# A change to a kernel

A Trainium2 kernel in raw Bass. Each change is traced through the code before it is run; then its result is given, and at the end why.

## The inputs

The reference program's inputs, by name, type and shape:

~~~text
L0_attn_x: float32 [8, 512, 128]
L0_attn_wavelengths: float32 [128]
L0_attn_phase_bias: float32 [128]
L0_attn_Wq: float32 [128, 128]
L0_attn_bq: float32 [128]
L0_attn_Wk: float32 [128, 128]
L0_attn_bk: float32 [128]
L0_attn_Wv: float32 [128, 128]
L0_attn_bv: float32 [128]
L0_attn_Wo: float32 [128, 128]
L0_attn_bo: float32 [128]
L0_ffn_gate_w: float32 [8, 128]
L0_ffn_expert_w: float32 [8, 128, 128]
L1_attn_W_in: float32 [128, 512]
L1_attn_K_conv: float32 [4, 1, 256]
L1_attn_b_conv: float32 [256]
L1_attn_W_x: float32 [128, 96]
L1_attn_W_dt: float32 [64, 256]
L1_attn_b_dt: float32 [256]
L1_attn_A_log: float32 [256, 16]
L1_attn_D: float32 [256]
L1_attn_W_out: float32 [256, 128]
L1_attn_b_out: float32 [128]
L1_ffn_sim_matrix: float32 [128, 16]
L1_ffn_gates: float32 [16]
L1_ffn_q_proj: float32 [16, 128, 64]
L1_ffn_k_proj: float32 [16, 128, 64]
L1_ffn_v_proj: float32 [16, 128, 64]
L1_ffn_o_proj: float32 [16, 64, 128]
~~~

## The kernel

This version passes the check below. Parts that the changes do not touch are left out, as marked.

~~~python
from contextlib import ExitStack
import math
import numpy as np
import concourse.bass as bass
from concourse import mybir
F32 = mybir.dt.float32
BF16 = mybir.dt.bfloat16
ALU = mybir.AluOpType
ACT = mybir.ActivationFunctionType
AX = mybir.AxisListType.X
P = 128
NB = 8
L = 512
NT = L // P
E1 = 8
E2 = 16
HD = 64
NS = 16
DI = 256
NH = DI // P
DR = 64
W3 = 96
EPS = 1e-5
TINY = 1e-24
LOW = -3.0e38
ROUND = 1.5 * 2.0 ** 23
TURN = float(np.nextafter(np.float32(2 * math.pi), np.float32(0)))
HEAD = 64
LEAD = 3
RING = 4
def seen(count):
    return count + HEAD
PAIRS = E2 // 2
UNIT = E2 + PAIRS
AHEAD = 2
def experts_at(r, b):
    base = 2 * NB * E1 + r * NB * UNIT
    return base + (b * UNIT - PAIRS if b else 0)
def pairs_at(r, b):
    return experts_at(r, b + 1) + (E2 if b < NB - 1 else 0)
def clock_of(i):
    return i if i < E2 else i + PAIRS if i < UNIT * NB - PAIRS else i + UNIT
def unit_at(u):
    b, e = divmod(u, UNIT)
    if e < E2:
        return u - (PAIRS if b else 0) if 0 <= b < NB else None
    return (u - PAIRS if b < NB else u - UNIT) if 1 <= b <= NB else None
CLOCK = range(-UNIT, UNIT * (NB + 1) + 8)
SLOTS = 8
LOOK = 5
def expert_before(r, m):
    r, m = divmod(r * NB * E2 + m - SLOTS, NB * E2)
    return experts_at(r, m // E2) + m % E2 + 1
def due(gens, u):
    for steps, start, at in gens:
        if u - start in at:
            next(steps)
def by_clock(front, front_at, back, back_at):
    return [(back(b), UNIT * b, back_at) for b in range(NB)] + [(front(b), UNIT * (b - 1), front_at) for b in range(NB)]
GROUP = 4
GT = GROUP * NT
FFN = NB * E1
HALF = GROUP * E1
FFN_CLOCK = range(-HALF, FFN + 4)
def ffn_clock(front, front_at, *more):
    return [(front(G), HALF * (G - 1), front_at) for G in range(NB // GROUP)] + list(more)
def ln_at(g):
    return g - NB * (1 if g < 2 * NB else 2)
UNITS = NH * NS
ALL = NB * UNITS
ON_POOL = (2, 5, 8, 11, 14)
HRING = 8
DRING = 6
FRONT7 = {"xT": -8, "rows": -6, "conv0": -4, "dlt": 0, "bcT": 2, "conv1": 8, "z0": 12, "z1": 16, "res0": 20, "res1": 22}
OUT7 = 6
SCAN_CLOCK = range(-UNITS - 14, ALL + 12)
def on_pool(k):
    return k % UNITS // NH in ON_POOL
def products(k, pool):
    return sum(on_pool(i) == pool for i in range(k))
def states_on_dve(s):
    return s - states_on_pool(s)
def states_on_pool(s):
    return sum(i % NS in ON_POOL for i in range(s))
def sum_at(k):
    return max(k + (6 if on_pool(k) else 3), k // UNITS * UNITS + 7)
SUM_ORDER = sorted(range(ALL), key=lambda k: (sum_at(k), k))
SUM_RANK = {k: i + 1 for i, k in enumerate(SUM_ORDER)}
TURNS = sorted([(UNITS * (b - 1) + at, name, b) for b in range(NB) for name, at in FRONT7.items()]
               + [(UNITS * (b + 1) + OUT7, "out", b) for b in range(NB)])
BEFORE7 = {TURNS[i + 1][1:]: TURNS[i][1:] for i in range(len(TURNS) - 1)}
IN7 = {turn[1:]: i + 1 for i, turn in enumerate(t for t in TURNS if t[1] not in ("xT", "out"))}
def sums_of(b, h):
    return max(SUM_RANK[b * UNITS + NH * s + h] for s in range(NS))
def on_clock(front, front_at, back=None, back_at=()):
    return ([(back(b), UNITS * (b + 1), back_at) for b in range(NB)] if back else []) + [(front(b), UNITS * (b - 1), front_at) for b in range(NB)]
def step(steps, slot, at):
    if slot in at:
        next(steps, None)
def finish(steps):
    for _ in steps:
        pass
def overlapped(front, main):
    finish(front(0, 0))
    for b in range(NB):
        main(b, b % 2, front(b + 1, 1 - b % 2) if b + 1 < NB else iter(()))
class Chain:
    def __init__(self, eng, sem):
        self.eng, self.sem, self.done = eng, sem, 0
    def link(self, instruction):
        instruction.then_inc(self.sem, 1)
        self.done += 1
        self.eng.wait_ge(self.sem, self.done)
def macaron(nc, x, wl, phase, WqT, bq, WkT, bk, Wv, bv, WoT, bo, gateT, expT, W_in, K_conv, b_conv, W_x,
            W_dt, b_dt, A_log, D, W_out, b_out, sim, gates, wqkv, wo2, out):
    with ExitStack() as ctx:
        def sb(name, shape, dt=F32):
            return ctx.enter_context(nc.sbuf_tensor(name, shape, dt))
        progress = []
        def sem(name):
            s = ctx.enter_context(nc.semaphore(name))
            progress.append(s)
            return s
        def plain(name):
            return ctx.enter_context(nc.semaphore(name))
        xs = sb("xs", [P, NB * L])
        ident = sb("ident", [P, P])
        identb = sb("identb", [P, P], BF16)
# ... lines 129 to 131 left out
        pick32 = sb("pick32", [W3, 32])
# ... lines 133 to 151 left out
        wx_sb = sb("wx_sb", [P, DR + 2 * NS])
# ... lines 153 to 162 left out
        A = sb("A", [P, NH, NS])
# ... lines 164 to 174 left out
        w3 = sb("w3", [P, NT, W3], BF16)
# ... lines 176 to 183 left out
        both = sb("both", [P, 16, L])
# ... lines 185 to 188 left out
        PT = both[:, 12:16, :]
# ... lines 190 to 202 left out
        xpad = sb("xpad", [P, L + 4])
# ... lines 204 to 208 left out
        dlt = sb("dlt", [DR + 1, L])
        az = sb("az", [P, L])
        ez = sb("ez", [P, L])
        lz = sb("lz", [P, L])
        dt_ = [sb(f"dt{i}", [P, NH, L]) for i in range(2)]
        du = [sb(f"du{i}", [P, NH, L]) for i in range(2)]
        bc_f = sb("bc_f", [P, NT, 32])
        bc_r = sb("bc_r", [P, NT, 32])
        bc3 = sb("bc3", [P, NT, W3], BF16)
        bcT3 = [sb(f"bcT3{i}", [W3, L], BF16) for i in range(2)]
        Bs = prob + prT
        dB = [both[:, i, :] for i in range(DRING)]
        hc = [both[:, DRING + i, :] for i in range(HRING)]
        yg = both[:, DRING + HRING:16, :]
        wide = [t[:, h, :] for t in dt_ + du for h in range(NH)]
        w_rows = nc.dram_tensor("w_rows", [2 * NB, E2, L], F32).ap()
        rows_sb = [t[0:E2, :] for t in (th, thr)]
        bc_dram = nc.dram_tensor("bc_dram", [NB, 2 * NS, L], F32).ap()
        bc_rows = xnT[0][0:2 * NS, :]
# ... lines 228 to 234 left out
        bank = [ctx.enter_context(nc.psum_tensor(f"bank{i}", [P, L], F32)) for i in range(8)]
# ... lines 236 to 269 left out
        ex_in = sem("ex_in")
        ex_out = sem("ex_out")
        qk_ps, turn_used, frac_made, feat_made, v_ps, v_made, s_ps, p_made = (
            sem(n) for n in ("qk_ps", "turn_used", "frac_made", "feat_made", "v_ps", "v_made", "s_ps", "p_made"))
        qkv_sb, qkT_ps, qkT_sb, sc_ps, nmax_made, prob_made, pT_ps, pT_sb, at_ps, at_sb = (
            sem(n) for n in ("qkv_sb", "qkT_ps", "qkT_sb", "sc_ps", "nmax_made", "prob_made", "pT_ps", "pT_sb", "at_ps", "at_sb"))
        nmr_made, bank7_ps, rows_read, dlt_sb, g_made, th_made, thr_made, u_made, Du_done, ez_made, ln_made, dt_made, gates_made, bc3_made, \
            bcT_sb, C_ps, dA_made, dB_made, h_made, hc_dve, hc_pool, hc_used, yg_made = (
                sem(n) for n in ("nmr_made", "bank7_ps", "rows_read", "dlt_sb", "g_made", "th_made", "thr_made", "u_made", "Du_done", "ez_made",
                                 "ln_made", "dt_made", "gates_made", "bc3_made", "bcT_sb", "C_ps",
                                 "dA_made", "dB_made", "h_made", "hc_dve", "hc_pool", "hc_used", "yg_made"))
        loads = [
            (wq_sb[:], WqT), (wk_sb[:], WkT), (wv_sb[:], Wv), (wo_sb[:], WoT),
            (cols[:, 0:1], wl.unsqueeze(1)), (cols[:, 1:2], phase.unsqueeze(1)), (cols[:, 2:3], bq.unsqueeze(1)),
            (cols[:, 3:4], bk.unsqueeze(1)), (cols[:, 4:5], bv.unsqueeze(1)),
            (bo_row[:], bo.unsqueeze(0).to_broadcast([P, P])),
# ... lines 286 to 295 left out
        LOADED = 16 * len(loads)
        xr = x.rearrange("b (j p) c -> b p j c", p=P)
        outr = out.rearrange("b (j p) c -> b p j c", p=P)
        def tile(b, j):
            return xs[:, bass.ds(b * L + j * P, P)]
        def seq(b):
            return xs[:, bass.ds(b * L, L)]
        def layer_end(eng, layer):
            eng.drain().then_inc(layer_done, 1)
            eng.wait_ge(layer_done, 4 * (layer + 1))
        block = ctx.enter_context(nc.Block())
        @block.sync
        def _(sp):
            def load_x(b):
                sp.dma_start(xs[:, b * L:(b + 1) * L].rearrange("p (j c) -> p j c", j=NT), xr[b]).then_inc(x_in[b // GROUP], 16)
# ... lines 311 to 321 left out
            def store(b):
                sp.wait_ge(acc_used, seen(5 * NB + b + 1))
                sp.dma_start(outr[b], xs[:, b * L:(b + 1) * L].rearrange("p (j c) -> p j c", j=NT)).then_inc(stored, 16)
            def rows_to_dram(r, b):
                sp.wait_ge(rows_made, seen(r * NB + b + 1))
                sp.dma_start(w_rows[r * NB + b], rows_sb[b % 2]).then_inc(rows_out, 16)
            def widen(r, m):
                n = r * NB * E2 + m
                c, e = divmod(m, E2)
                if e == 0:
                    sp.wait_ge(rows_out, 16 * (r * NB + c + 1))
                if n >= SLOTS:
                    sp.wait_ge(xe_made, seen(expert_before(r, m)))
                sp.dma_start(wide[n % SLOTS], w_rows[r * NB + c, e:e + 1, :].to_broadcast([P, L])).then_inc(wide_in[n % SLOTS], 16)
            def bc_to_dram(b):
                sp.wait_ge(dlt_sb, seen(2 * (b + 1)))
                sp.dma_start(bc_dram[b], bc_rows).then_inc(bc_out, 16)
            def widen_B(s):
                b, e = divmod(s, NS)
                if e == 0:
                    sp.wait_ge(bc_out, 16 * (b + 1))
                if s >= RING:
                    sp.wait_ge(dB_made, seen(NH * (s + 1 - RING)))
                sp.dma_start(Bs[s % RING][:], bc_dram[b, e:e + 1, :].to_broadcast([P, L])).then_inc(B_in[s % RING], 16)
            def widen_C(s):
                b, e = divmod(s, NS)
                n = states_on_pool(s)
                if n >= 2:
                    sp.wait_ge(hc_pool, seen(NH * (n - 1)))
                sp.dma_start(Cs[n % 2], bc_dram[b, NS + e:NS + e + 1, :].to_broadcast([P, L])).then_inc(C_in[n % 2], 16)
            def scan():
                for U in SCAN_CLOCK:
                    if (U - 2) % UNITS == 0 and 0 <= (U - 2) // UNITS + 1 < NB:
                        bc_to_dram((U - 2) // UNITS + 1)
                    if U % 2 and 0 <= (U + 9) // 2 < NB * NS:
                        widen_B((U + 9) // 2)
                    if U % 2 == 0 and 0 <= (U + 6) // 2 < NB * NS and (U + 6) // 2 % NS in ON_POOL:
                        widen_C((U + 6) // 2)
            for r in range(2):
                if r:
# ... lines 362 to 374 left out
        def _(pool):
# ... lines 376 to 387 left out
            def rest_of_constants():
                chain.link(pool.memset(ones[:], 1.0))
                chain.link(pool.memset(causal[:], 0.0))
                chain.link(pool.affine_select(out=causal[:], in_=causal[:], compare_op=ALU.is_ge, fill=LOW, base=0,
                                              pattern=[[-1, P]], channel_multiplier=1))
                chain.link(pool.iota(rev[:], pattern=[[0, NT], [-1, E2]], base=E2, channel_multiplier=0,
                                     allow_small_or_imprecise_dtypes=True))
                for m in (xpad[:, 0:1], xpad[:, L + 1:L + 4], w3[:], bc3[:]):
                    chain.link(pool.memset(m, 0.0))
                chain.link(pool.memset(ones3[:], 1.0))
                chain.link(pool.memset(dlt[DR:DR + 1, :], 1.0))
                pool.memset(vext[:, :, P:P + 2], 1.0).then_inc(set_pool, 1)
                pool.wait_ge(w_in, LOADED)
                pool.tensor_copy(taps.rearrange("p a c -> p (a c)").rearrange("p (k c) -> p k c", c=P),
# ... lines 402 to 406 left out
            def group_rstd(r, G):
                pool.wait_ge(gvar_made, seen(r * 2 + G + 1))
                pool.tensor_tensor(grstd[:], gve[:], half_neg[:, 0:GT], ALU.pow).then_inc(grstd_made, 1)
            def rstd_of(g):
                pool.wait_ge(ln_var, seen(ln_at(g) + 1))
                pool.tensor_tensor(rstd[:], ve[:], half_neg[:, 0:NT], ALU.pow).then_inc(ln_rstd, 1)
            def invn_of(n):
                pool.wait_ge(nsq_made, seen(n + 1))
                pool.tensor_tensor(invn[:], nsq[:], half_neg[:, 0:NT], ALU.pow).then_inc(invn_made, 1)
            def norms(layer):
                for b in range(NB):
                    rstd_of(layer * NB + b)
                    if layer in (3, 5):
                        invn_of((layer // 4) * NB + b)
            def scan(layer):
                def front(b):
                    pool.wait_ge(xn_made, seen(NT * (layer * NB + b)))
                    rstd_of(layer * NB + b)
                    yield
                    for h in range(NH):
                        pool.wait_ge(dt_made, seen(NH * b + h + 1))
                        pool.wait_ge(u_made, seen(NH * b + h + 1))
                        pool.tensor_tensor(du[b % 2][:, h, :], dt_[b % 2][:, h, :], u2[b % 2][:, h, :], ALU.mult).then_inc(gates_made, 1)
                        yield
                def dB_of(k):
                    b, s, h = k // UNITS, k // NH, k % NH
                    if k % UNITS < NH:
                        pool.wait_ge(gates_made, seen(NH * b + h + 1))
                    pool.wait_ge(B_in[s % RING], 16 * (s // RING + 1))
                    if k >= DRING:
                        pool.wait_ge(h_made, seen(k + 1 - DRING))
                    pool.tensor_tensor(dB[k % DRING], du[b % 2][:, h, :], Bs[s % RING][:], ALU.mult).then_inc(dB_made, 1)
                def times_C(k):
                    n = states_on_pool(k // NH)
                    pool.wait_ge(C_in[n % 2], 16 * (n // 2 + 1))
                    pool.wait_ge(h_made, seen(k + 1))
                    if k >= HRING:
                        pool.wait_ge(hc_used, seen(SUM_RANK[k - HRING]))
                    pool.tensor_tensor(hc[k % HRING], hs[k % HRING][:], Cs[n % 2], ALU.mult).then_inc(hc_pool, 1)
                steps = on_clock(front, (-12, 17, 21))
                for U in SCAN_CLOCK:
                    if 0 <= U + 3 < ALL:
                        dB_of(U + 3)
                    for k in (U - 4, U - 3):
                        if 0 <= k < ALL and on_pool(k) and U == k + 3 + k % NH:
                            times_C(k)
                    due(steps, U)
# ... lines 454 to 480 left out
        def _(act):
            act.preload_act_table_set("exp_and_others")
            def xT_copy(g, par, reader=None, count=None, ps=0):
                act.wait_ge(xT_ps, seen(g + 1))
                if reader is not None:
                    act.wait_ge(reader, seen(count))
                act.activation(xnT[par][:], bank[ps][:], ACT.Copy).then_inc(xT_sb, 1)
            def ffn(layer, r):
                def front(G):
                    def normed(s):
                        g = layer * NB + GROUP * G + s
                        act.wait_ge(gnmr_made, seen(2 * r + G + 1))
                        act.wait_ge(xT_ps, seen(g - 1))
                        for j in range(NT):
                            k = NT * s + j
                            act.activation((xn_odd if s % 2 else xn)[:, j, :], tile(GROUP * G + s, j), ACT.Identity,
                                           bias=gnmr[:, k:k + 1], scale=grstd[:, k:k + 1]).then_inc(xn_made, 1)
                    def turned(s):
                        b = GROUP * G + s
                        act.wait_ge(xT_ps, seen(layer * NB + b + 1))
                        act.activation(gxT[b], bank[0][:], ACT.Copy).then_inc(xT_sb, 1)
# ... lines 502 to 523 left out
                def prep():
                    act.wait_ge(w_in, LOADED)
                    act.activation(sig[:], sig[:], ACT.Exp, scale=-1.0).then_inc(set_act, 1)
                    act.activation(A[:], A[:], ACT.Exp).then_inc(set_act, 1)
                    act.wait_ge(set_pe, 1)
                    act.activation(wvo[:], bank[0][:, 0:P], ACT.Copy).then_inc(set_act, 1)
                    yield
                    act.wait_ge(set_pe, 4)
                    for k in range(2):
                        act.activation(tap_rows[k][:], bank[4 + k][:], ACT.Copy).then_inc(set_act, 1)
                    yield
# ... lines 535 to 538 left out
                def front(b, par):
                    xT_copy(layer * NB + b, par, v_ps, b - 1)
                    yield
                    act.wait_ge(s_ps, seen(NT * b))
                    for k in range(4):
                        act.wait_ge(frac_made, seen(4 * b + k + 1))
                        act.activation(feat[:, k, :], frac[:, k, :], ACT.Sin, scale=TURN).then_inc(feat_made, 1)
                    yield
                def main(b, par, ahead):
                    act.wait_ge(acc_ps, seen(b))
                    for k in range(NT):
                        act.wait_ge(s_ps, seen(NT * b + k + 1))
                        act.activation(PT[:, k, :], bank[2 + k % 2][:], ACT.Exp, scale=1.0 / math.sqrt(P)).then_inc(p_made, 1)
                        step(ahead, k, (0,))
                    finish(ahead)
# ... lines 554 to 592 left out
                def qkv_copies(b):
                    act.wait_ge(xe_used, seen(experts_at(r, b) + E2))
                    for h in range(2):
                        qkv = bank[4 + h][:, 0:2 * 3 * HD].rearrange("p (j c) -> p j c", j=2)
                        act.activation(qk_sb[:, 2 * h:2 * h + 2, :], qkv[:, :, 0:P], ACT.Copy).then_inc(qkv_sb, 1)
                        for d in range(2):
                            act.activation(v2[:, 2 * h:2 * h + 2, d, :], qkv[:, :, P:3 * HD], ACT.Copy).then_inc(qkv_sb, 1)
# ... lines 600 to 604 left out
            def scan(layer):
                def front(b):
                    g, par = layer * NB + b, b % 2
                    act.wait_ge(nmr_made, seen(b + 1))
                    act.wait_ge(xT_ps, seen(g))
                    for j in range(NT):
                        act.activation(xn[:, j, :], tile(b, j), ACT.Identity, bias=nmr[:, j:j + 1], scale=rstd[:, j:j + 1]).then_inc(xn_made, 1)
                    yield
                    act.wait_ge(xT_ps, seen(g + 1))
                    act.activation(xpad[:, 1:L + 1], bank[7][:], ACT.Copy).then_inc(xT_sb, 1)
                    yield
                    def tanh_u(h):
                        act.wait_ge(bank7_ps, seen(IN7[f"conv{h}", b]))
                        act.activation(th[:], bank[7][:], ACT.Tanh, scale=0.5).then_inc(th_made, 1)
                    if b == 0:
                        act.preload_act_table_set("exp_and_others")
                    tanh_u(0)
                    yield
                    act.wait_ge(bank7_ps, seen(IN7["dlt", b]))
                    act.activation(dlt[0:DR, :], bank[7][0:DR, :], ACT.Copy).then_inc(dlt_sb, 1)
                    if b:
                        act.wait_ge(bc_out, 16 * b)
                    act.activation(bc_rows, bank[7][DR:W3, :], ACT.Copy).then_inc(dlt_sb, 1)
                    yield
                    act.wait_ge(bank7_ps, seen(IN7["bcT", b]))
                    act.activation(bcT3[par][:], bank[7][0:W3, 0:L // 2].bitcast(BF16), ACT.Copy).then_inc(bcT_sb, 1)
                    yield
                    tanh_u(1)
                    yield
                    act.preload_act_table_set("natural_log_exp_and_others")
                    for h in range(NH):
                        n = 2 * (NH * b + h)
                        act.wait_ge(bank7_ps, seen(IN7[f"z{h}", b]))
                        act.activation(az[:], bank[7][:], ACT.Abs).then_inc(ez_made, 1)
                        act.wait_ge(ez_made, seen(n + 1))
                        act.activation(ez[:], az[:], ACT.Exp, scale=-1.0).then_inc(ez_made, 1)
                        yield
                        act.wait_ge(ez_made, seen(n + 2))
                        act.activation(lz[:], ez[:], ACT.Ln, bias=1.0).then_inc(ln_made, 1)
                        yield
                    act.preload_act_table_set("exp_and_others")
                    for h in range(NH):
                        act.wait_ge(bank7_ps, seen(IN7[f"res{h}", b]))
                        act.activation(thr[:], bank[7][:], ACT.Tanh, scale=0.5).then_inc(thr_made, 1)
                        yield
                def decay_of(k):
                    b, s, h = k // UNITS, k // NH % NS, k % NH
                    if s == 0:
                        act.wait_ge(dt_made, seen(NH * b + h + 1))
                    if k >= len(decay):
                        act.wait_ge(h_made, seen(k + 1 - len(decay)))
                    act.activation(decay[k % len(decay)][:], dt_[b % 2][:, h, :], ACT.Exp, scale=A[:, h, s:s + 1]).then_inc(dA_made, 1)
                steps = on_clock(front, (-10, -7, -1, 1, 3, 11, 13, 14, 17, 18, 21, 23))
                for U in SCAN_CLOCK:
                    if 0 <= U + 2 < ALL:
                        decay_of(U + 2)
                    due(steps, U)
            for layer, work in enumerate((lambda: ffn(0, 0), lambda: attention(1), lambda: ffn(2, 1),
                                          lambda: routed(3, 0), lambda: scan(4), lambda: routed(5, 1))):
# ... lines 664 to 666 left out
        def _(pe):
            def xT(g, ps=0):
                pe.wait_ge(xT_sb, seen(g))
                for j in range(NT):
                    pe.wait_ge(xn_made, seen(NT * g + j + 1))
                    m = pe.transpose(bank[ps][:, j * P:(j + 1) * P], xn[:, j, :], ident[:])
                m.then_inc(xT_ps, 1)
            def logits(g, n, par, w, e):
                pe.wait_ge(xT_sb, seen(g + 1))
                pe.wait_ge(wT_sb, seen(n))
                for j in range(NT):
                    m = pe.matmul(bank[1][:, j * e:(j + 1) * e], xnT[par][:, j * P:(j + 1) * P], w[:, 0:e], start=True, stop=True)
                m.then_inc(lg_ps, 1)
# ... lines 680 to 682 left out
                    def turned(s):
                        g = layer * NB + GROUP * G + s
                        pe.wait_ge(xT_sb, seen(g))
                        for j in range(NT):
                            pe.wait_ge(xn_made, seen(NT * g + j + 1))
                            m = pe.transpose(bank[0][:, j * P:(j + 1) * P], (xn_odd if s % 2 else xn)[:, j, :], ident[:])
                        m.then_inc(xT_ps, 1)
                    def scored(s):
                        b = GROUP * G + s
                        pe.wait_ge(xT_sb, seen(layer * NB + b + 1))
                        for j in range(NT):
                            k = NT * s + j
                            m = pe.matmul(bank[1][:, k * E1:(k + 1) * E1], gxT[b][:, j * P:(j + 1) * P], gate_sb[:], start=True, stop=True)
                        m.then_inc(lg_ps, 1)
# ... lines 697 to 744 left out
                def spread(u):
                    b, e = divmod(u, E1)
                    if e == 0:
                        pe.wait_ge(wT_sb, seen(r * NB + b + 1))
                    if u > 1:
                        pe.wait_ge(xe_made, seen(base + u - 1))
                    pe.matmul(bank[2 + u % 2][:], pick[:, e, :], gwT[b][:], start=True, stop=True).then_inc(bc_ps, 1)
                def unit(u):
                    b, e = divmod(u, E1)
                    pe.wait_ge(xe_made, seen(base + u + 1))
                    if e == 0 and b > 1:
                        pe.wait_ge(acc_used, seen(layer * NB + b - 1))
                    for j in range(NT):
                        m = pe.matmul(bank[7 - b % 2][:, j * P:(j + 1) * P], xe[u % RING][:, j * P:(j + 1) * P], exp_sb[:, e, :],
                                      start=(e == 0 and j == 0), stop=(e == E1 - 1 and j == NT - 1))
                    m.then_inc(xe_used, 1)
# ... lines 761 to 805 left out
            def routed(layer, r):
# ... lines 807 to 830 left out
                    def scores(t):
                        pe.wait_ge(prob_made, seen(NT * n + t))
                        s = bank[6]
                        q = qT[:, t * P:(t + 1) * P]
                        pe.matmul(s[:, t * P:(t + 1) * P], q, kT[:, t * P:(t + 1) * P], start=True, stop=False)
                        m = pe.matmul(s[:, t * P:(t + 1) * P], identb[:], causal[:], start=False, stop=True)
                        if t:
                            m = pe.matmul(s[:, 0:t * P], q, kT[:, 0:t * P], start=True, stop=True)
                        m.then_inc(sc_ps, 1)
                    def turned(t):
                        pe.wait_ge(prob_made, seen(NT * n + t + 1))
                        pe.wait_ge(pT_sb, seen(NT * n + t))
                        for k in range(t + 1):
                            m = pe.transpose(bank[0][:, k * P:(k + 1) * P], prob[t % 2][:, k * P:(k + 1) * P], ident[:])
                        m.then_inc(pT_ps, 1)
                    def attended(t):
                        if t == 0:
                            pe.wait_ge(acc_used, seen(g))
                        pe.wait_ge(pT_sb, seen(NT * n + t + 1))
                        for k in range(t + 1):
                            m = pe.matmul(bank[7][:, t * P:(t + 1) * P], v2[:, k, :, :].rearrange("p a c -> p (a c)"),
                                          prT[t % 2][:, k * P:(k + 1) * P], start=(k == 0), stop=(k == t))
                        m.then_inc(at_ps, 1)
# ... lines 854 to 894 left out
                def spread(c, k):
                    p = c * PAIRS + k
                    if p > 1:
                        q, m = divmod(p - 2, PAIRS)
                        pe.wait_ge(xe_made, seen(pairs_at(r, q) + m + 1))
                    pe.matmul(bank[2 + p % 2][:], pick2[:, k, :, :].rearrange("p a c -> p (a c)"), wT3[c % 3][:], start=True, stop=True).then_inc(bc_ps, 1)
                steps = by_clock(front, (5, 7, 16, 18), back, (18, 20, 23, 26, 28, 29, 30, 31, 32, 33))
                for u in CLOCK:
# ... lines 903 to 909 left out
            def scan(layer):
                def into_bank7(name, b):
                    if (name, b) not in BEFORE7:
                        return
                    last, c = BEFORE7[name, b]
                    h = int(last[-1]) if last[-1] in "01" else 0
                    if last == "xT":
                        pe.wait_ge(xT_sb, seen(layer * NB + c + 1))
                    elif last == "rows":
                        pe.wait_ge(rows_read, seen(c + 1))
                    elif last == "bcT":
                        pe.wait_ge(bcT_sb, seen(c + 1))
                    elif last == "dlt":
                        pe.wait_ge(dlt_sb, seen(2 * (c + 1)))
                    elif last == "out":
                        pe.wait_ge(acc_used, seen(layer * NB + c + 1))
                    else:
                        pe.wait_ge({"conv": u_made, "res": g_made, "z": dt_made}[last[:-1]], seen(NH * c + h + 1))
                def front(b):
                    g, par = layer * NB + b, b % 2
                    into_bank7("xT", b)
                    for j in range(NT):
                        pe.wait_ge(xn_made, seen(NT * g + j + 1))
                        m = pe.transpose(bank[7][:, j * P:(j + 1) * P], xn[:, j, :], ident[:])
                    m.then_inc(xT_ps, 1)
                    yield
                    pe.wait_ge(xT_sb, seen(g + 1))
                    into_bank7("rows", b)
                    for j in range(NT):
                        m = pe.matmul(bank[7][:, j * 32:(j + 1) * 32], xpad[:, 1 + j * P:1 + (j + 1) * P], wx_sb[:, DR:DR + 32], start=True, stop=True)
                    m.then_inc(bank7_ps, 1)
                    yield
                    def conv(h):
                        into_bank7(f"conv{h}", b)
                        pe.matmul(bank[7][:], bias3[:, P + h * P:P + (h + 1) * P], ones3[:], start=True, stop=False)
                        for tap in range(4):
                            m = pe.matmul(bank[7][:], wcv[:, tap, h * P:(h + 1) * P], xpad[:, tap:tap + L], start=False, stop=(tap == 3))
                            if tap == 1:
                                yield
                        m.then_inc(bank7_ps, 1)
                        yield
                    yield from conv(0)
                    into_bank7("dlt", b)
                    pe.matmul(bank[7][0:W3, :], wx_sb[:], xpad[:, 1:L + 1], start=True, stop=True).then_inc(bank7_ps, 1)
                    yield
                    pe.wait_ge(bc3_made, seen(b + 1))
                    into_bank7("bcT", b)
                    rows = bank[7][0:W3, 0:L // 2].bitcast(BF16)
                    for j in range(NT):
                        m = pe.transpose(rows[:, j * P:(j + 1) * P], bc3[:, j, :], identb[:])
                    m.then_inc(bank7_ps, 1)
                    yield
                    yield from conv(1)
                    for h in range(NH):
                        into_bank7(f"z{h}", b)
                        pe.matmul(bank[7][:], wdt_sb[:, h * P:(h + 1) * P], dlt[:], start=True, stop=True).then_inc(bank7_ps, 1)
                        yield
                    for h in range(NH):
                        into_bank7(f"res{h}", b)
                        pe.matmul(bank[7][:], win_sb[:, DI + h * P:DI + (h + 1) * P], xpad[:, 1:L + 1], start=True, stop=True).then_inc(bank7_ps, 1)
                        yield
                def back(b):
                    into_bank7("out", b)
                    pe.matmul(bank[7][:], ones3[:, 0:P], bout3[:], start=True, stop=False)
                    for h in range(NH):
                        pe.wait_ge(yg_made, seen(NH * b + h + 1))
                        for j in range(NT):
                            m = pe.matmul(bank[7][:, j * P:(j + 1) * P], yg[:, h, j * P:(j + 1) * P], wout_sb[:, h, :],
                                          start=False, stop=(h == NH - 1 and j == NT - 1))
                    m.then_inc(acc_ps, 1)
                    yield
                def spread_C(s):
                    d = states_on_dve(s)
                    if s % NS == 0:
                        pe.wait_ge(bcT_sb, seen(s // NS + 1))
                    if d >= 2:
                        pe.wait_ge(hc_dve, seen(NH * (d - 1)))
                    pe.matmul(C_bank[d % 2][:], pick[:, NS + s % NS, :], bcT3[s // NS % 2][:], start=True, stop=True).then_inc(C_ps, 1)
                def skip_u(b, h):
                    pe.wait_ge(u_made, seen(NH * b + h + 1))
                    if b:
                        pe.wait_ge(yg_made, seen(NH * (b - 1) + h + 1))
                    pe.matmul(bank[4 + h][:], Dmat[:, h, :], u2[b % 2][:, h, :], start=True, stop=False).then_inc(Du_done, 1)
                def sum_of(k):
                    pool = on_pool(k)
                    pe.wait_ge(hc_pool if pool else hc_dve, seen(products(k + 1, pool)))
                    pe.matmul(bank[4 + k % NH][:], ident[:], hc[k % HRING], start=False, stop=(SUM_RANK[k] == sums_of(k // UNITS, k % NH))).then_inc(hc_used, 1)
                steps = on_clock(front, (-8, -6, -4, -2, 0, 2, 8, 10, 12, 16, 20, 22), back, (OUT7,))
                for U in SCAN_CLOCK:
                    for h in range(NH):
                        if 0 <= U < ALL and U % UNITS == 5 + h:
                            skip_u(U // UNITS, h)
                    for k in range(max(0, U - 8), min(ALL, U)):
                        if sum_at(k) == U:
# ... lines 1004 to 1012 left out
        def _(dve):
            chain = Chain(dve, chain_dve)
            link = chain.link
            def over(v, e):
                return v.unsqueeze(2).to_broadcast([P, NT, e])
            def over16(v):
                return v.unsqueeze(2).to_broadcast([P, GT, E1])
            dve.wait_ge(set_pool, 2)
            link(dve.tensor_copy(identb[:], ident[:]))
            link(dve.tensor_copy(pick[:], pick32[:].unsqueeze(2).to_broadcast([W3, 32, P])))
            dve.tensor_copy(pick2[:].rearrange("k e a c -> k (e a) c"), pick32[:, 0:E2].unsqueeze(2).to_broadcast([W3, E2, HD])).then_inc(set_dve, 1)
            def norm(g, b, split=False):
                for j in range(NT):
                    last = dve.bn_stats(stats[:, 6 * j:6 * j + 6], tile(b, j))
                link(last)
                if split:
                    yield
                st = stats[:].rearrange("p (j k) -> p j k", k=6)
                dve.tensor_tensor(mv[:, :, 0], st[:, :, 1], st[:, :, 4], ALU.add)
                dve.tensor_tensor(mv[:, :, 1], st[:, :, 2], st[:, :, 5], ALU.add)
                link(dve.tensor_tensor(ve[:], st[:, :, 1], st[:, :, 4], ALU.subtract))
                dve.tensor_scalar(mv[:, :, 0], mv[:, :, 0], 0.5, None, ALU.mult)
                link(dve.scalar_tensor_tensor(ve[:], ve[:], 0.25, ve[:], ALU.mult, ALU.mult))
                link(dve.scalar_tensor_tensor(mv[:, :, 1], mv[:, :, 1], 1.0 / P, ve[:], ALU.mult, ALU.add))
                dve.tensor_scalar(ve[:], mv[:, :, 1], EPS, None, ALU.add).then_inc(ln_var, 1)
                yield
                dve.wait_ge(ln_rstd, seen(ln_at(g) + 1))
                dve.wait_ge(xT_ps, seen(g))
                for j in range(NT):
                    dve.tensor_scalar(xn[:, j, :], tile(b, j), mv[:, j, 0:1], rstd[:, j:j + 1], ALU.subtract, ALU.mult).then_inc(xn_made, 1)
                yield
            def argmax(v, top, onehot, e):
                link(dve.tensor_reduce(top, v, AX, ALU.max))
                link(dve.tensor_tensor(eq[:, :, 0:e], v, over(top, e), ALU.is_equal))
                link(dve.tensor_tensor(pos[:, :, 0:e], eq[:, :, 0:e], rev[:, :, 0:e], ALU.mult))
                link(dve.tensor_reduce(p1[:], pos[:, :, 0:e], AX, ALU.max))
                link(dve.tensor_tensor(onehot, rev[:, :, 0:e], over(p1[:], e), ALU.is_equal))
            def top_two(e):
                argmax(lg[:, :, 0:e], m1[:], oh1[:, :, 0:e], e)
                link(dve.scalar_tensor_tensor(rem[:, :, 0:e], oh1[:, :, 0:e], LOW, lg[:, :, 0:e], ALU.mult, ALU.add))
                yield
                argmax(rem[:, :, 0:e], m2[:], oh2[:, :, 0:e], e)
            def three_parts(v, r, parts, e, done):
                link(dve.tensor_copy(parts[:, :, 0:e], v))
                link(dve.tensor_tensor(r, v, parts[:, :, 0:e], ALU.subtract))
                link(dve.tensor_copy(parts[:, :, 32:32 + e], r))
                link(dve.tensor_tensor(r, r, parts[:, :, 32:32 + e], ALU.subtract))
                dve.tensor_copy(parts[:, :, 64:64 + e], r).then_inc(done, 1)
# ... lines 1061 to 1145 left out
                def residual(b):
                    dve.wait_ge(xe_used, seen(base + E1 * (b + 1)))
                    dve.scalar_tensor_tensor(seq(b), bank[7 - b % 2][:], 0.5, seq(b), ALU.mult, ALU.add).then_inc(acc_used, 1)
# ... lines 1149 to 1179 left out
                def main(b, par, ahead):
                    for _ in range(3):
                        next(ahead, None)
                    dve.wait_ge(acc_ps, seen(b + 1))
                    for h in range(2):
                        pv = bank[(7, 1)[h]][:, 0:2 * (P + 2)].rearrange("p (j c) -> p j c", j=2)
                        link(dve.reciprocal(rden[:, 2 * h:2 * h + 2], pv[:, :, P]))
                    for j in range(NT):
                        o = (j % 2) * (P + 2)
                        m = dve.scalar_tensor_tensor(tile(b, j), bank[(7, 1)[j // 2]][:, o:o + P], rden[:, j:j + 1], tile(b, j), ALU.mult, ALU.add)
                    m.then_inc(acc_used, 1)
                    finish(ahead)
# ... lines 1192 to 1263 left out
            def scan(layer):
                def front(b):
                    g, par = layer * NB + b, b % 2
                    next(norm(g, b))
                    yield
                    dve.wait_ge(ln_rstd, seen(ln_at(g) + 1))
                    dve.wait_ge(xn_made, seen(NT * g))
                    dve.scalar_tensor_tensor(nmr[:], mv[:, :, 0], -1.0, rstd[:], ALU.mult, ALU.mult).then_inc(nmr_made, 1)
                    yield
                    dve.wait_ge(bank7_ps, seen(IN7["rows", b]))
                    dve.tensor_copy(bc_f[:], bank[7][:, 0:NT * 32].rearrange("p (j e) -> p j e", e=32)).then_inc(rows_read, 1)
                    dve.wait_ge(rows_read, seen(b + 1))
                    if b:
                        dve.wait_ge(bcT_sb, seen(b))
                    three_parts(bc_f[:], bc_r[:], bc3, 32, bc3_made)
                    yield
                    def u_of(h):
                        dve.wait_ge(th_made, seen(NH * b + h + 1))
                        if b >= 2:
                            dve.wait_ge(Du_done, seen(NH * (b - 2) + h + 1))
                        dve.scalar_tensor_tensor(u2[par][:, h, :], th[:], 1.0, bank[7][:], ALU.add, ALU.mult).then_inc(u_made, 1)
                    u_of(0)
                    yield
                    u_of(1)
                    yield
                    for h in range(NH):
                        dve.wait_ge(ln_made, seen(NH * b + h + 1))
                        dve.scalar_tensor_tensor(dt_[par][:, h, :], bank[7][:], 0.0, lz[:], ALU.max, ALU.add).then_inc(dt_made, 1)
                        yield
                    for h in range(NH):
                        dve.wait_ge(thr_made, seen(NH * b + h + 1))
                        dve.scalar_tensor_tensor(g2[par][:, h, :], thr[:], 1.0, bank[7][:], ALU.add, ALU.mult).then_inc(g_made, 1)
                        yield
                def back(b):
                    par = b % 2
                    for h in range(NH):
                        dve.wait_ge(hc_used, seen(sums_of(b, h)))
                        if b:
                            dve.wait_ge(acc_ps, seen(NB + b))
                        dve.scalar_tensor_tensor(yg[:, h, :], bank[4 + h][:], 0.25, g2[par][:, h, :], ALU.mult, ALU.mult).then_inc(yg_made, 1)
                        yield
                    dve.wait_ge(acc_ps, seen(NB + b + 1))
                    dve.tensor_tensor(seq(b), seq(b), bank[7][:], ALU.add).then_inc(acc_used, 1)
                    yield
                def times_C(k):
                    dve.wait_ge(h_made, seen(k + 1))
                    d = states_on_dve(k // NH)
                    dve.wait_ge(C_ps, seen(d + 1))
                    if k >= HRING:
                        dve.wait_ge(hc_used, seen(SUM_RANK[k - HRING]))
                    dve.tensor_tensor(hc[k % HRING], hs[k % HRING][:], C_bank[d % 2][:], ALU.mult).then_inc(hc_dve, 1)
                def scan_of(k):
                    dve.wait_ge(dA_made, seen(k + 1))
                    dve.wait_ge(dB_made, seen(k + 1))
                    if k >= HRING:
                        pool = on_pool(k - HRING)
                        dve.wait_ge(hc_pool if pool else hc_dve, seen(products(k - HRING + 1, pool)))
                    dve.tensor_tensor_scan(hs[k % HRING][:], decay[k % len(decay)][:], dB[k % DRING], 0.0, ALU.mult, ALU.add).then_inc(h_made, 1)
                steps = on_clock(front, (-13, -11, -5, 0, 12, 15, 19, 22, 24), back, (4, 5, 8))
                for U in SCAN_CLOCK:
                    if 0 <= U < ALL:
                        scan_of(U)
                    if 0 <= U - 1 < ALL and not on_pool(U - 1):
                        times_C(U - 1)
                    due(steps, U)
# ... lines 1329 to 1332 left out
def kernel(**inputs):
# ... lines 1334 to 1352 left out
    for name, v in laid.items():
        v = _np.ascontiguousarray(v)
        arrays[f"in_{name}_dram"] = v
        args.append(nc.dram_tensor(f"in_{name}_dram", v.shape, _mybir.dt.from_np(v.dtype), kind="ExternalInput").ap())
    args.append(nc.dram_tensor("out_0_dram", (8, 512, 128), _mybir.dt.float32, kind="ExternalOutput").ap())
# ... lines 1358 to 1361 left out
~~~

## The check

Each version is built for the chip and then run in the instruction-level simulator with its race detector on. The run must end, and the outputs must be finite and agree with the reference within bounds. A version can fail by a data race, a semaphore race, a deadlock, NaN or inf, wrong values, a read of memory that it has not written, or a refusal by the build. The simulator fills memory that was never written with NaN and refuses most reads of bytes that still belong to an earlier tile.

## Change 1, to the kernel above

~~~diff
--- before.py
+++ after.py
@@ -71,8 +71,8 @@
 ON_POOL = (2, 5, 8, 11, 14)
 HRING = 8
 DRING = 6
-FRONT7 = {"xT": -8, "rows": -6, "conv0": -4, "dlt": 0, "bcT": 2, "conv1": 8, "z0": 12, "z1": 16, "res0": 20, "res1": 22}
-OUT7 = 6
+FRONT7 = {"xT": -6, "conv0": -4, "dlt": 1, "conv1": 9, "z0": 14, "z1": 18, "res0": 22, "res1": 24}
+OUT7 = 7
 SCAN_CLOCK = range(-UNITS - 14, ALL + 12)
 def on_pool(k):
     return k % UNITS // NH in ON_POOL
@@ -212,9 +212,7 @@
         lz = sb("lz", [P, L])
         dt_ = [sb(f"dt{i}", [P, NH, L]) for i in range(2)]
         du = [sb(f"du{i}", [P, NH, L]) for i in range(2)]
-        bc_f = sb("bc_f", [P, NT, 32])
-        bc_r = sb("bc_r", [P, NT, 32])
-        bc3 = sb("bc3", [P, NT, W3], BF16)
+        less = sb("less", [64, 32], BF16)
         bcT3 = [sb(f"bcT3{i}", [W3, L], BF16) for i in range(2)]
         Bs = prob + prT
         dB = [both[:, i, :] for i in range(DRING)]
@@ -273,10 +271,10 @@
             sem(n) for n in ("qk_ps", "turn_used", "frac_made", "feat_made", "v_ps", "v_made", "s_ps", "p_made"))
         qkv_sb, qkT_ps, qkT_sb, sc_ps, nmax_made, prob_made, pT_ps, pT_sb, at_ps, at_sb = (
             sem(n) for n in ("qkv_sb", "qkT_ps", "qkT_sb", "sc_ps", "nmax_made", "prob_made", "pT_ps", "pT_sb", "at_ps", "at_sb"))
-        nmr_made, bank7_ps, rows_read, dlt_sb, g_made, th_made, thr_made, u_made, Du_done, ez_made, ln_made, dt_made, gates_made, bc3_made, \
+        nmr_made, bank7_ps, part_ps, dlt_sb, g_made, th_made, thr_made, u_made, Du_done, ez_made, ln_made, dt_made, gates_made, \
             bcT_sb, C_ps, dA_made, dB_made, h_made, hc_dve, hc_pool, hc_used, yg_made = (
-                sem(n) for n in ("nmr_made", "bank7_ps", "rows_read", "dlt_sb", "g_made", "th_made", "thr_made", "u_made", "Du_done", "ez_made",
-                                 "ln_made", "dt_made", "gates_made", "bc3_made", "bcT_sb", "C_ps",
+                sem(n) for n in ("nmr_made", "bank7_ps", "part_ps", "dlt_sb", "g_made", "th_made", "thr_made", "u_made", "Du_done", "ez_made",
+                                 "ln_made", "dt_made", "gates_made", "bcT_sb", "C_ps",
                                  "dA_made", "dB_made", "h_made", "hc_dve", "hc_pool", "hc_used", "yg_made"))
         loads = [
             (wq_sb[:], WqT), (wk_sb[:], WkT), (wv_sb[:], Wv), (wo_sb[:], WoT),
@@ -351,8 +349,8 @@
                 sp.dma_start(Cs[n % 2], bc_dram[b, NS + e:NS + e + 1, :].to_broadcast([P, L])).then_inc(C_in[n % 2], 16)
             def scan():
                 for U in SCAN_CLOCK:
-                    if (U - 2) % UNITS == 0 and 0 <= (U - 2) // UNITS + 1 < NB:
-                        bc_to_dram((U - 2) // UNITS + 1)
+                    if (U - 4) % UNITS == 0 and 0 <= (U - 4) // UNITS + 1 < NB:
+                        bc_to_dram((U - 4) // UNITS + 1)
                     if U % 2 and 0 <= (U + 9) // 2 < NB * NS:
                         widen_B((U + 9) // 2)
                     if U % 2 == 0 and 0 <= (U + 6) // 2 < NB * NS and (U + 6) // 2 % NS in ON_POOL:
@@ -392,7 +390,7 @@
                                               pattern=[[-1, P]], channel_multiplier=1))
                 chain.link(pool.iota(rev[:], pattern=[[0, NT], [-1, E2]], base=E2, channel_multiplier=0,
                                      allow_small_or_imprecise_dtypes=True))
-                for m in (xpad[:, 0:1], xpad[:, L + 1:L + 4], w3[:], bc3[:]):
+                for m in (xpad[:, 0:1], xpad[:, L + 1:L + 4], w3[:]):
                     chain.link(pool.memset(m, 0.0))
                 chain.link(pool.memset(ones3[:], 1.0))
                 chain.link(pool.memset(dlt[DR:DR + 1, :], 1.0))
@@ -443,7 +441,7 @@
                     if k >= HRING:
                         pool.wait_ge(hc_used, seen(SUM_RANK[k - HRING]))
                     pool.tensor_tensor(hc[k % HRING], hs[k % HRING][:], Cs[n % 2], ALU.mult).then_inc(hc_pool, 1)
-                steps = on_clock(front, (-12, 17, 21))
+                steps = on_clock(front, (-12, 19, 23))
                 for U in SCAN_CLOCK:
                     if 0 <= U + 3 < ALL:
                         dB_of(U + 3)
@@ -625,10 +623,12 @@
                     if b:
                         act.wait_ge(bc_out, 16 * b)
                     act.activation(bc_rows, bank[7][DR:W3, :], ACT.Copy).then_inc(dlt_sb, 1)
-                    yield
-                    act.wait_ge(bank7_ps, seen(IN7["bcT", b]))
-                    act.activation(bcT3[par][:], bank[7][0:W3, 0:L // 2].bitcast(BF16), ACT.Copy).then_inc(bcT_sb, 1)
-                    yield
+                    act.activation(bcT3[par][0:32, :], bank[7][DR:W3, :], ACT.Copy).then_inc(bcT_sb, 1)
+                    yield
+                    for part in (1, 2):
+                        act.wait_ge(part_ps, seen(2 * b + part))
+                        act.activation(bcT3[par][32 * part:32 * (part + 1), :], bank[7][0:32, :], ACT.Copy).then_inc(bcT_sb, 1)
+                        yield
                     tanh_u(1)
                     yield
                     act.preload_act_table_set("natural_log_exp_and_others")
@@ -654,7 +654,7 @@
                     if k >= len(decay):
                         act.wait_ge(h_made, seen(k + 1 - len(decay)))
                     act.activation(decay[k % len(decay)][:], dt_[b % 2][:, h, :], ACT.Exp, scale=A[:, h, s:s + 1]).then_inc(dA_made, 1)
-                steps = on_clock(front, (-10, -7, -1, 1, 3, 11, 13, 14, 17, 18, 21, 23))
+                steps = on_clock(front, (-10, -5, -1, 2, 4, 6, 12, 15, 16, 19, 20, 23, 25))
                 for U in SCAN_CLOCK:
                     if 0 <= U + 2 < ALL:
                         decay_of(U + 2)
@@ -915,12 +915,8 @@
                     h = int(last[-1]) if last[-1] in "01" else 0
                     if last == "xT":
                         pe.wait_ge(xT_sb, seen(layer * NB + c + 1))
-                    elif last == "rows":
-                        pe.wait_ge(rows_read, seen(c + 1))
-                    elif last == "bcT":
-                        pe.wait_ge(bcT_sb, seen(c + 1))
                     elif last == "dlt":
-                        pe.wait_ge(dlt_sb, seen(2 * (c + 1)))
+                        pe.wait_ge(bcT_sb, seen(3 * (c + 1)))
                     elif last == "out":
                         pe.wait_ge(acc_used, seen(layer * NB + c + 1))
                     else:
@@ -934,11 +930,6 @@
                     m.then_inc(xT_ps, 1)
                     yield
                     pe.wait_ge(xT_sb, seen(g + 1))
-                    into_bank7("rows", b)
-                    for j in range(NT):
-                        m = pe.matmul(bank[7][:, j * 32:(j + 1) * 32], xpad[:, 1 + j * P:1 + (j + 1) * P], wx_sb[:, DR:DR + 32], start=True, stop=True)
-                    m.then_inc(bank7_ps, 1)
-                    yield
                     def conv(h):
                         into_bank7(f"conv{h}", b)
                         pe.matmul(bank[7][:], bias3[:, P + h * P:P + (h + 1) * P], ones3[:], start=True, stop=False)
@@ -952,13 +943,14 @@
                     into_bank7("dlt", b)
                     pe.matmul(bank[7][0:W3, :], wx_sb[:], xpad[:, 1:L + 1], start=True, stop=True).then_inc(bank7_ps, 1)
                     yield
-                    pe.wait_ge(bc3_made, seen(b + 1))
-                    into_bank7("bcT", b)
-                    rows = bank[7][0:W3, 0:L // 2].bitcast(BF16)
-                    for j in range(NT):
-                        m = pe.transpose(rows[:, j * P:(j + 1) * P], bc3[:, j, :], identb[:])
-                    m.then_inc(bank7_ps, 1)
-                    yield
+                    for part in range(2):
+                        pe.wait_ge(dlt_sb, seen(2 * (b + 1)))
+                        pe.wait_ge(bcT_sb, seen(3 * b + part + 1))
+                        pe.matmul(bank[7][0:32, :], ident[0:32, 0:32], bc_rows, start=True, stop=False)
+                        for k in range(part + 1):
+                            m = pe.matmul(bank[7][0:32, :], less[32 * k:32 * (k + 1), :], bcT3[par][32 * k:32 * (k + 1), :], start=False, stop=(k == part))
+                        m.then_inc(part_ps, 1)
+                        yield
                     yield from conv(1)
                     for h in range(NH):
                         into_bank7(f"z{h}", b)
@@ -981,7 +973,7 @@
                 def spread_C(s):
                     d = states_on_dve(s)
                     if s % NS == 0:
-                        pe.wait_ge(bcT_sb, seen(s // NS + 1))
+                        pe.wait_ge(bcT_sb, seen(3 * (s // NS + 1)))
                     if d >= 2:
                         pe.wait_ge(hc_dve, seen(NH * (d - 1)))
                     pe.matmul(C_bank[d % 2][:], pick[:, NS + s % NS, :], bcT3[s // NS % 2][:], start=True, stop=True).then_inc(C_ps, 1)
@@ -994,7 +986,7 @@
                     pool = on_pool(k)
                     pe.wait_ge(hc_pool if pool else hc_dve, seen(products(k + 1, pool)))
                     pe.matmul(bank[4 + k % NH][:], ident[:], hc[k % HRING], start=False, stop=(SUM_RANK[k] == sums_of(k // UNITS, k % NH))).then_inc(hc_used, 1)
-                steps = on_clock(front, (-8, -6, -4, -2, 0, 2, 8, 10, 12, 16, 20, 22), back, (OUT7,))
+                steps = on_clock(front, (-6, -4, -2, 1, 3, 5, 9, 11, 14, 18, 22, 24), back, (OUT7,))
                 for U in SCAN_CLOCK:
                     for h in range(NH):
                         if 0 <= U < ALL and U % UNITS == 5 + h:
@@ -1019,6 +1011,7 @@
                 return v.unsqueeze(2).to_broadcast([P, GT, E1])
             dve.wait_ge(set_pool, 2)
             link(dve.tensor_copy(identb[:], ident[:]))
+            link(dve.tensor_scalar(less[:], pick32[0:64, :], -1.0, None, ALU.mult))
             link(dve.tensor_copy(pick[:], pick32[:].unsqueeze(2).to_broadcast([W3, 32, P])))
             dve.tensor_copy(pick2[:].rearrange("k e a c -> k (e a) c"), pick32[:, 0:E2].unsqueeze(2).to_broadcast([W3, E2, HD])).then_inc(set_dve, 1)
             def norm(g, b, split=False):
@@ -1270,13 +1263,6 @@
                     dve.wait_ge(xn_made, seen(NT * g))
                     dve.scalar_tensor_tensor(nmr[:], mv[:, :, 0], -1.0, rstd[:], ALU.mult, ALU.mult).then_inc(nmr_made, 1)
                     yield
-                    dve.wait_ge(bank7_ps, seen(IN7["rows", b]))
-                    dve.tensor_copy(bc_f[:], bank[7][:, 0:NT * 32].rearrange("p (j e) -> p j e", e=32)).then_inc(rows_read, 1)
-                    dve.wait_ge(rows_read, seen(b + 1))
-                    if b:
-                        dve.wait_ge(bcT_sb, seen(b))
-                    three_parts(bc_f[:], bc_r[:], bc3, 32, bc3_made)
-                    yield
                     def u_of(h):
                         dve.wait_ge(th_made, seen(NH * b + h + 1))
                         if b >= 2:
@@ -1319,7 +1305,7 @@
                         pool = on_pool(k - HRING)
                         dve.wait_ge(hc_pool if pool else hc_dve, seen(products(k - HRING + 1, pool)))
                     dve.tensor_tensor_scan(hs[k % HRING][:], decay[k % len(decay)][:], dB[k % DRING], 0.0, ALU.mult, ALU.add).then_inc(h_made, 1)
-                steps = on_clock(front, (-13, -11, -5, 0, 12, 15, 19, 22, 24), back, (4, 5, 8))
+                steps = on_clock(front, (-13, -11, 1, 14, 17, 21, 24, 26), back, (4, 5, 9))
                 for U in SCAN_CLOCK:
                     if 0 <= U < ALL:
                         scan_of(U)
~~~

### Trace

1. The diff in order:
   - `FRONT7` loses "rows" and "bcT" and shifts its turns; `OUT7` goes 6 to 7.
   - `bc_f`, `bc_r`, `bc3` go; `less` [64,32] BF16 comes.
   - Semaphores `rows_read`, `bc3_made` go; `part_ps` comes, through `sem`, so it joins `progress`.
   - SP: `bc_to_dram` at offset 4. Pool: no `bc3` memset; front slots (-12, 19, 23).
   - ACT: `bcT3` written in three 32-row pieces, `bcT_sb` now 3 per block.
   - PE: the "rows" matmuls and the bf16 transposes go; two accumulation groups into `bank[7][0:32, :]` come. `spread_C` waits for `3 * (s // NS + 1)`.
   - DVE: `less` is made in the prologue; the `three_parts` step goes from scan; slots are renumbered.

2. Do slots match yields?
   - PE front: xT 1, conv0 2, dlt 1, parts 2, conv1 2, z 2, res 2 = 12; the tuple has 12.
   - ACT: xn, xpad, tanh0, dlt, part 1, part 2, tanh1, then 4 for z, 2 for res = 13; the tuple has 13.
   - DVE: norm, nmr, u0, u1, dt0, dt1, g0, g1 = 8 of 8. Pool 3 of 3.
   - DVE's earliest slot, block 0 at -32-13 = -45, lies inside `SCAN_CLOCK`, which starts at -46.

3. Does `IN7` still count `bank7_ps`? Turns that count are conv0, dlt, conv1, z0, z1, res0, res1: 7 per block. PE increments `bank7_ps` once in each, and the parts increment `part_ps` instead. For b=0: conv0 1, dlt 2, conv1 3, and so on to 7; b=1 starts at 8, after res1 of b=0 (24 against 26). The counts agree.

4. Who precedes whom in bank 7? `out` of b falls at 32(b+1)+7, between dlt (+1) and conv1 (+9) of front b+2. For b=0, `BEFORE7["out",0]` is dlt of block 2, so PE waits for `bcT_sb` 9. Conv1 of block 2 then waits for `acc_used` of block 0. For front 0, conv1 follows dlt directly and waits for `bcT_sb` 3. The last out, b=7 at 263, follows out of b=6 at 231, so it waits for that one's `acc_used`. xT of b (at -6, i.e. +26 of the preceding block) follows res1 and waits for `g_made`. Every reader is covered.

5. Can part 0 overwrite what ACT still reads? The group waits for `dlt_sb` 2(b+1) and `bcT_sb` 3b+1. ACT's three reads of the dlt result increment exactly those: two `dlt_sb` and one `bcT_sb`. For b=0 that is 2 and 1; for b=3, 8 and 10; for b=7, 16 and 22. Part 1 waits for `seen(3 * b + part + 1)`, that is 3b+2, given after ACT has read part 0's result and written rows 32 to 63. ACT waits for `part_ps` 2b+1 and 2b+2. No increment can stand in for another.

6. Arithmetic. `bcT3` rows 0 to 31 hold bf16(x). Part 0 forms x - p0 by `ident[0:32, 0:32]` times `bc_rows`, plus `less` times p0; part 1 forms x - p0 - p1. The first matmul has `start=True`, which clears the has_written bits of bank 7 in quadrant 0; the rest add. `stop` falls on k == part. `spread_C` sums 96 rows through `pick`, which is consistent with `pick32` repeating an identity every 32 rows; its construction is not printed. The same three bf16 parts result as from the removed `three_parts`.

7. Who writes `less` before PE reads it? DVE, linked on its chain before `pick2` increments `set_dve`. PE's prologue is left out, but its use of `pick` and `pick2` in earlier layers depends on later DVE prologue writes. DVE waits for `set_pool` before reading `pick32`, as the pick copy does.

8. Is the overwrite of `bcT3[par]` two blocks later ordered, now that the "bcT" turn and its waits are gone? ACT writes after `bank7_ps` of dlt of b. PE issues that dlt only after `u_made` for conv0 of b, made by DVE at offset 1. Before it, DVE's queue ran the last `times_C` of block b-2 (offset -1), which waited for that `C_ps`. So `spread_C` had finished reading: `pe.wait_ge({"conv": u_made, ...}` settles it.

9. `bc_rows` has a new reader, the part matmuls. The next block's write comes later on ACT than its own waits for `part_ps` 2b+2. The DMA reader is held by `bc_out`, 16*b. SP at offset 4 waits for `dlt_sb` made at 2.

10. Removed DVE waits, beside the chain of `three_parts`: "rows", `rows_read` b+1, `bcT_sb` b. They guarded `bc_f` and `bc3`, which no longer exist. `xpad` for b is rewritten by ACT at -5 after `xT_ps` g+1; PE's xT is queued behind res1 of b-1, the last reader.

11. Deadlock? The chain is DVE u0 (1), PE dlt (1), ACT (2), PE part (3), ACT (4), PE part (5), ACT (6), PE out (7), DVE (9), PE conv1 (9).
    - DVE at 4 and 5 needs sums at 34 and 35, offsets 2 and 3, on PE. `skip_u` at 5 and 6 needs yg from DVE at 4 and 5.
    - ACT `decay_of` at U=4 asks for `h_made` of a k well behind, provided `len(decay)` is a few; that line is left out.
    - Later: conv1 (9, 11), tanh (12), u1 (14), z0 (14), ACT 15 and 16, dt0 (17), Pool 19, z1 (18), dt1 (21), Pool 23. Each waits on a slot not later than its own, with no loop. dt is ready by 21, and `decay_of` needs it at offset 30.

12. Operand rules. Both operands of the ident matmul are read as fp32 (`xnT`'s declaration is left out); `less` and `bcT3` are bf16. Starts are partitions 0, 32 and 64, ACT's shifted copies included. Bank output is fp32, 32 partitions. Space shrinks: 1792 bytes go, 64 come.

13. Row tiles. In part 1 the k=0 matmul uses rows 0 to 31 and k=1 rows 32 to 63, both into bank 7 quadrant 0, with nothing between. The Trainium skill's PSUM page says that different row tiles must not access one PSUM bank at the same time, and that colliding writes raise an error on silicon. Its TensorE page also says matmuls start and end in program order, while row-packed ones overlap in time. So this is a real hazard on the chip. Whether the check's race detector counts two matmuls of one queue as a conflict is not settled by the printed lines.

14. Weighing: counts, waits and arithmetic close throughout. The riskiest new access is `less[32 * k:32 * (k + 1), :]` at k=1, accumulating from another row tile into the same bank. Queue order gives the right sum; only a check for row-tile bank conflicts would reject it. A pass is the likelier outcome, with a PSUM conflict as the main alternative.

Verdict before the run: it passes the check (chance of passing: 69 in 100).

### Result

The version failed with a data race.

~~~text
PsumBankConflict: PSUM bank conflict (core 0): PE WRITE(bank7) and the earlier PE WRITE(bank7) both use PSUM bank 7, partitions 0-31, and nothing orders them: the earlier instruction is PE instruction #2369 and engine PE is only synchronized with PE instructions through #2367. PSUM collision: two Tensor Engine matmuls from different row tiles (stationary operands at SBUF partitions 0 and 32, tiling mode 32x32) write the same PSUM bank quadrant (partitions 0-31 and 0-31) without ordering. The PE array runs different row tiles of one tiling mode concurrently; on trn2 this is NRT error 1004 (PSUM_COLLISION) at 4 or more fp32 columns per matmul and silently wrong sums at 1-2 columns.
Prior Instruction I-7858 :  PE Matmult out=[dt.float32@bank7_set:[[512, 32], [1, 512]]] in=[dt.bfloat16@bcT30_set:[[512, 32], [1, 512]], dt.bfloat16@less_set:[[32, 32], [1, 32]]] start_tensor_calc=False stop_tensor_calc=False tile_size=(32, 32) tile_position=(0, 0) 
Current Instruction I-7859 :  PE Matmult out=[dt.float32@bank7_set:[[512, 32], [1, 512]]] in=[dt.bfloat16@bcT30_set+16384:[[512, 32], [1, 512]], dt.bfloat16@less_set+1024:[[32, 32], [1, 32]]] start_tensor_calc=False stop_tensor_calc=True tile_size=(32, 32) tile_position=(32, 0)  update:S[part_ps]++1
~~~

## Trying a fix

Step 13 found it: `less[32 * k:32 * (k + 1), :]` puts I-7858 on tile_position (0, 0) and I-7859 on (32, 0), both writing bank 7, partitions 0-31. The repair can keep one row origin; a single K=64 matmul sums both parts without a wait.

~~~diff
--- before.py
+++ after.py
@@ -948,7 +948,6 @@
                         pe.wait_ge(bcT_sb, seen(3 * b + part + 1))
                         pe.matmul(bank[7][0:32, :], ident[0:32, 0:32], bc_rows, start=True, stop=False)
-                        for k in range(part + 1):
-                            m = pe.matmul(bank[7][0:32, :], less[32 * k:32 * (k + 1), :], bcT3[par][32 * k:32 * (k + 1), :], start=False, stop=(k == part))
-                        m.then_inc(part_ps, 1)
+                        rows = 32 * (part + 1)
+                        pe.matmul(bank[7][0:32, :], less[0:rows, :], bcT3[par][0:rows, :], start=False, stop=True).then_inc(part_ps, 1)
                         yield
                     yield from conv(1)
~~~

Part 1 becomes one matmul over rows 0 to 63, starting at partition 0 like the `ident` matmul before it, so no second row tile of the 32x32 mode writes bank 7. `less` is expected to repeat the negated identity, giving x - p0 - p1 as before; `part_ps` still rises twice per block. The remaining risks are the mixed 32- and 64-row groups and a later fault that the stop hid; both look smaller than the evidence for a pass. Chance of passing: 85 in 100.

The patched version passed the check.

The pass confirms that the single `less` matmul per part removes the conflict and that the result stays within bounds; the patched version was not run on a chip. The patch cures the fault: the array adds the two parts itself, and both matmuls of each group start at partition 0, so no two row tiles of one tiling mode write the bank. It adds no wait and gives up no part of the change. That `less` repeats the negated identity rested on the left-out construction of `pick32`.

## Why change 1 failed

The Trainium skill's PSUM page gives the rule: two TensorE writes from different row tiles of one tiling mode must not meet in one bank and 32-partition quadrant, and software has to order them. Before the change DVE did the subtractions in `three_parts`, and the transposes read `bc3` over all 128 partitions, so no second row tile arose. On a chip, 512 columns per matmul could be expected to end in the collision error.

The trace in hindsight. Step 13 found the exact pair, then left it open: "Whether the check's race detector counts two matmuls of one queue as a conflict is not settled by the printed lines." The check as stated runs a race detector, and step 13 had already cited the rule that such writes must not meet and called the hazard real. That was enough to expect a failure.

Step 14 is then false: "Queue order gives the right sum" assumes that the program order of matmuls protects different row tiles, although step 13 had noted that they overlap in time. With the hazard established, it had to outrank the closed counts.

Step 8 has a small slip: the last `times_C` of block b-2 runs at offset 0, not -1, because `times_C(U - 1)` trails the scan by one. `u_of(0)` at offset 1 still follows it, so the conclusion stands.

To carry over. When a change adds matmuls with fewer than 128 contraction rows, write down each one's start partition and its output bank and quadrant. Two different row tiles of one tiling mode in the same bank and quadrant need an ordering beyond PE queue order.
